# A change to a kernel

A Trainium2 kernel in Tile. Each change is traced through the code before it is run; then its result is given, and at the end why.

## The inputs

From the reference program:

~~~python
kernel_name = 'mk_flamingo_gated_d1_seqx_r8_ae8b08'
~~~

The reference program's inputs, by name, type and shape:

~~~text
x: float32 [128, 64, 128]
ctx_1024: float32 [128, 64, 128]
mask_BxS2_ik0: int32 [128, 64]
g_xattn: float32 [1]
g_ffn: float32 [1]
L0_xattn_WQ: float32 [128, 128]
L0_xattn_WK: float32 [128, 128]
L0_xattn_WV: float32 [128, 128]
L0_xattn_WO: float32 [128, 128]
L0_ffn_gate_w: float32 [8, 128]
L0_ffn_gate_b: float32 [8]
L0_ffn_w1: float32 [8, 128, 128]
L0_ffn_b1: float32 [8, 128]
L0_ffn_w3: float32 [8, 128, 128]
L0_ffn_b3: float32 [8, 128]
L0_ffn_w2: float32 [8, 128, 128]
L0_ffn_b2: float32 [8, 128]
L0_ffn_ws1: float32 [256, 128]
L0_ffn_bs1: float32 [256]
L0_ffn_ws3: float32 [256, 128]
L0_ffn_bs3: float32 [256]
L0_ffn_ws2: float32 [128, 256]
L0_ffn_bs2: float32 [128]
~~~

## The kernel

This version passes the check below.

~~~python
import math
from contextlib import ExitStack
import numpy as np
import concourse.bass as bass
import concourse.tile as tile
from concourse import mybir
F32 = mybir.dt.float32
FR = mybir.dt.float32r
BF = mybir.dt.bfloat16
HP = mybir.dt.float16
I32 = mybir.dt.int32
AF = mybir.ActivationFunctionType
ALU = mybir.AluOpType
AX = mybir.AxisListType
PSUM = bass.MemoryType.PSUM
DRAM = bass.MemoryType.DRAM
NB, S, D = 128, 64, 128
T = NB * S
CB = 8
CT = CB * S
NCH = NB // CB
ST = 2 * CT
NPAIR = 28
ROW = 132
DUMP = 8 * 128
QSC = 16.0
BIG = 60000.0
def constants():
    p = np.arange(128)
    q32 = p % 32
    eye = np.eye(128, dtype=np.float32)
    f, h = {}, {}
    f["ident"] = eye
    f["rsel"] = q32[:, None] == q32[None, :]
    f["rexp"] = (p[:, None] // 32) == np.arange(4)[None, :]
    f["negi"] = -eye
    f["rev"] = (8 - np.arange(8))[None, :] * np.ones((128, 1))
    f["iota"] = p[:, None]
    pr = [(a, b) for a in range(8) for b in range(a + 1, 8)]
    f["elo"] = np.array([a for a, b in pr])[None, :] * np.ones((128, 1))
    f["ehi"] = np.array([b for a, b in pr])[None, :] * np.ones((128, 1))
    f["inv"] = np.full((128, 128), 1.0 / 128.0)
    r = np.arange(128)
    f["osel"] = ((r % 16)[:, None] == np.arange(16)[None, :]) & (r[:, None] < 48)
    f["pc3"] = np.stack([(r >= 1), (r >= 2)], 1)
    f["pc"] = np.stack([(r >= 16), (r >= 32)], 1)
    same = (p[:, None] // 32) == (p[None, :] // 32)
    tri = q32[:, None] > q32[None, :]
    h["fdiag"] = np.where(same & tri, -BIG, 0.0)
    h["irep"] = np.where(q32[:, None] == (np.arange(512)[None, :] % 32), BIG, 0.0)
    kk = np.arange(CT)[None, :] % 64
    k32 = np.arange(32)
    h2 = {}
    h2["frep"] = np.tile(np.where(k32[:, None] > k32[None, :], -BIG, 0.0), (1, CT // 32))
    h2["krep"] = np.where(kk - 32 == k32[:, None], BIG, 0.0)
    h["lstr"] = p[:, None] < p[None, :]
    h["ones"] = np.ones((128, 128))
    off, packs = {}, {}
    for nm, d, dt in (("cf", f, np.float32), ("ch", h, np.float16), ("cm", h2, np.float16)):
        o = 0
        for k, v in d.items():
            off[k] = (nm, o, v.shape[1])
            o += v.shape[1]
        packs[nm] = np.ascontiguousarray(np.concatenate([v.astype(dt) for v in d.values()], 1))
    i = np.zeros((128, 64 + 8), np.int32)
    i[:, :64] = np.arange(64)[None, :] * 128 + p[:, None]
    i[:, 64:] = T + np.arange(8)[None, :] * 128 + p[:, None]
    packs["ci"] = i
    return packs, off
PACKS, OFF = constants()
CENT = np.eye(128, dtype=np.float32) - np.float32(1.0 / 128.0)
OPT = {}
class K:
    def __init__(s, ctx, tc, A, nch):
        s.ctx, s.tc, s.nc, s.A, s.nch = ctx, tc, tc.nc, A, nch
        e = ctx.enter_context
        s.cp = e(tc.tile_pool(name="cp", bufs=1))
        s.dr = e(tc.tile_pool(name="dr", bufs=2, space=DRAM))
        s.steps = {}
        s.st = {c: {} for c in range(nch)}
        s.sx = {e: {} for e in range(nch // 2)}
        s.mvs, s.kins = {}, {}
    def at(s, n, f):
        s.steps.setdefault(n, []).append(f)
    def const(s, n):
        if n == "cent":
            return s.w3[:, 2]
        nm, o, w = OFF[n]
        return s.packs[nm][:, o:o + w]
    def masks(s, i):
        fr, kr = OFF["frep"], OFF["krep"]
        q = s.nc.scalar.dma_start if i == 0 else (lambda a, b: s.sync(a, b, 0))
        q(s.Kx[i][96:128].rearrange("p a b t -> p (a b) t"),
                    s.A["cm"][:, kr[1]:kr[1] + kr[2]].unsqueeze(1).to_broadcast([32, 16, CT]))
        q(s.Qs[i][96:128], s.A["cm"][:, fr[1]:fr[1] + fr[2]].unsqueeze(1).to_broadcast([32, 4, CT]))
    def setup(s):
        nc, A, cp, tp = s.nc, s.A, s.cp, s.tp
        s.Qs, s.Kx, s.Vx, s.oh = [], [], [], []
        for i in range(2):
            s.Qs.append(s.kp.tile([128, 4, CT], HP, tag=f"Qs{i}", name=f"Qs{i}"))
            s.Kx.append(s.kp.tile([128, 4, 4, CT], HP, tag=f"Kx{i}", name=f"Kx{i}"))
            s.Vx.append(s.kp.tile([128, 2 * CB, 4, 36], F32, tag=f"Vx{i}", name=f"Vx{i}"))
            s.oh.append(s.kp.tile([48, 16, 32], BF, tag=f"oh{i}", name=f"oh{i}"))
        s.packs = {}
        s.w3 = cp.tile([128, 3, 128], F32, name="w3s")
        s.packs["cf"] = cp.tile([128, PACKS["cf"].shape[1]], F32, name="cf")
        s.packs["ch"] = cp.tile([128, PACKS["ch"].shape[1]], HP, name="ch")
        s.wts = cp.tile([128, 3, 128], F32, name="wts3")
        s.wv, s.wo, s.wop = s.wts[:, 0], s.wts[:, 1], s.wts[:, 2]
        mi = tp.tile([128, 256], I32, name="mi")
        g2 = tp.tile([128, 2], F32, name="g2")
        m3 = tp.tile([48, 8, 32], I32, name="m3")
        s.load_c(0, 1)
        nc.scalar.dma_start(s.w3, A["wqk"].rearrange("w p d -> p w d"))
        s.load_c(0, 2)
        s.load_x(0)
        s.masks(0)
        nc.sync.dma_start(s.wts, A["wvo"].rearrange("w p d -> p w d"))
        nc.sync.dma_start(s.packs["cf"], A["cf"])
        nc.sync.dma_start(s.packs["ch"], A["ch"])
        nc.sync.dma_start(mi, A["maskT"])
        nc.sync.dma_start(g2, A["g2"])
        nc.sync.dma_start(m3, A["mask3"])
        kv = s.Kx[0].rearrange("p a b t -> p (a b t)").bitcast(F32)
        nc.vector.memset(kv[0:96, 0:2560], 0.0)
        nc.gpsimd.memset(kv[0:96, 2560:4096], 0.0)
        s.vinit(0)
        s.wqc = cp.tile([128, 128], F32, name="wqc")
        s.proj(0, "k")
        s.qkout(0, "k")
        wps = s.po.tile([128, 512], F32, tag="po", name="wps")
        nc.tensor.matmul(wps[:, :128], s.w3[:, 2], s.w3[:, 0], start=True, stop=True)
        nc.vector.tensor_copy(s.wqc, wps[:, :128])
        s.proj(0, "q")
        s.qkout(0, "q")
        s.kin(0)
        s.qin(0)
        s.vproj(0)
        s.vout(0)
        s.vin(0)
        for R in range(4):
            s.stats1(0, R)
        s.rstd(-2)
        s.scale(0)
        s.negb = cp.tile([128, 128], FR, name="negb")
        nc.vector.tensor_copy(s.negb, s.const("negi"))
        s.nm = cp.tile([128, 256], F32, name="nm")
        nc.vector.tensor_scalar(s.nm, mi, 0.0, 1.0 / (math.sqrt(8.0) * QSC * QSC), ALU.is_equal, ALU.mult)
        s.scale2(0)
        s.tg = cp.tile([128, 2], F32, name="tg")
        nc.scalar.activation(s.tg, g2, AF.Tanh)
        s.ones3 = cp.tile([3, 128], BF, name="ones3")
        nc.vector.memset(s.ones3, 1.0)
        s.mf = cp.tile([48, 8, 32], F32, name="mf")
        nc.vector.tensor_scalar(s.mf, m3, 0.0, None, ALU.not_equal)
        s.meanfix(0)
    def vinit(s, i):
        s.nc.gpsimd.memset(s.Vx[i], 0.0)
        for g in range(4):
            s.nc.gpsimd.memset(s.Vx[i][g * 32:g * 32 + 32, :, g, 32:36], 1.0)
    def setup2(s):
        nc = s.nc
        s.masks(1)
        kv = s.Kx[1].rearrange("p a b t -> p (a b t)").bitcast(F32)
        with s.tc.issue_after(s.rx0):
            nc.gpsimd.memset(kv[0:96], 0.0)
            s.vinit(1)
    def load_c(s, c, part=3):
        st = s.st[c]
        for i, (n, a) in enumerate((("cT", "ctxT"), ("xT", "xT"))):
            if part >> i & 1:
                st[n] = s.io.tile([128, CT], F32, tag=n, name=f"{n}{c}")
                s.sync(st[n], s.A[a][:, c * CT:(c + 1) * CT], c - 3)
    def sync(s, dst, src, after=None):
        k = max([a for a in s.kins if after is not None and a <= max(after, 0)], default=None)
        with (ExitStack() if k is None else s.tc.issue_after(s.kins[k])):
            return s.nc.sync.dma_start(dst, src)
    def load_x(s, e):
        st = s.sx[e]
        st["x"] = s.io.tile([128, 8, 128], F32, tag="x", name=f"x{e}", bufs=3)
        s.sync(st["x"], s.A["x"][e * ST:(e + 1) * ST, :].rearrange("(t p) d -> p t d", p=128), 2 * e - 4)
    def proj(s, c, o):
        nc, st = s.nc, s.st[c]
        n, w = ("xT", s.wqc) if o == "q" else ("cT", s.w3[:, 1])
        oh = st[o + "h"] = s.wk.tile([128, CT], HP, tag=o + "h", name=f"{o}h{c}")
        ol = st[o + "l"] = s.wk.tile([128, CT], HP, tag=o + "l", name=f"{o}l{c}")
        p = s.pp.tile([128, 512], F32, tag="pm", name=f"p{o}{c}")
        nc.tensor.matmul(p, w, st[n], start=True, stop=True)
        f = s.wk.tile([128, 512], F32, tag="pf", name=f"f{o}{c}")
        nc.scalar.activation(f, p, AF.Copy, scale=QSC)
        nc.scalar.activation(oh, p, AF.Copy, scale=QSC)
        (nc.gpsimd if c else nc.vector).tensor_tensor(ol, f, oh, ALU.subtract)
    def vproj(s, c):
        nc, st = s.nc, s.st[c]
        st["v"] = s.wk.tile([128, 4, 128], F32, tag="v", name=f"v{c}")
        p = s.pp.tile([128, 4, 128], F32, tag="pm", name=f"pv{c}")
        for j in range(4):
            nc.tensor.matmul(p[:, j], st["cT"][:, j * 128:(j + 1) * 128], s.wv, start=True, stop=True, skip_group_check=True)
        nc.scalar.copy(st["v"], p)
    def qkout(s, c, o):
        st = s.st[c]
        d = st[o + "d"] = s.dr.tile([4, 3, 32, CT], HP, tag=o + "d", name=f"{o}d{c}")
        for part, n in enumerate("hhl" if o == "q" else "hlh"):
            s.nc.sync.dma_start(d[:, part], st[o + n])
    def vout(s, c):
        st = s.st[c]
        st["vd"] = s.dr.tile([4, 128, 128], F32, tag="vd", name=f"vd{c}")
        s.nc.sync.dma_start(st["vd"].rearrange("t p c -> p t c"), st["v"])
    def kin(s, c):
        kx = s.Kx[c % 2]
        for h in range(4):
            k = s.nc.sync.dma_start(kx[h * 24:h * 24 + 24, :, h, :], s.st[c]["kd"][h].rearrange("a (d g) t -> (a d) g t", g=4))
        s.kins[c] = k.ins
    def qin(s, c):
        s.nc.sync.dma_start(s.Qs[c % 2][0:96], s.st[c]["qd"].rearrange("h a (d g) t -> (h a d) g t", g=4))
    def vin(s, c):
        for g in range(4):
            s.nc.sync.dma_start(s.Vx[c % 2][g * 32:(g + 1) * 32, :, g, 0:32],
                                s.st[c]["vd"].rearrange("t (x k) (g c) -> k (t x) g c", k=32, g=4)[:, :, g, :])
    def mv(s, i):
        if i not in s.mvs:
            s.mvs[i] = s.sm.tile([128, 2, 8, 2], F32, tag="mv", name=f"mv{i}", bufs=3)
        return s.mvs[i]
    def stats1(s, e, R):
        if OPT.get("st1act", 0) and e:
            nc, st = s.nc, s.sx[e]
            if R == 0:
                st["m1"] = s.sm.tile([128, 2, 8], F32, tag="m1", name=f"m1{e}")
            m, sl = st["m1"], slice(R * 2, R * 2 + 2)
            jk = s.sm.tile([128, 128], F32, tag="jk", name=f"jk{e}{R}", bufs=1)
            for t in range(R * 2, R * 2 + 2):
                nc.scalar.activation(jk, st["x"][:, t], AF.Copy, accum_out=m[:, 0, t:t + 1])
            nc.gpsimd.tensor_scalar(m[:, 0, sl], m[:, 0, sl], -1.0 / 128, None, ALU.mult)
            for t in range(R * 2, R * 2 + 2):
                nc.scalar.activation(jk, st["x"][:, t], AF.Square, bias=m[:, 0, t:t + 1], accum_out=m[:, 1, t:t + 1])
            nc.gpsimd.tensor_scalar(s.mv(e - 2)[:, 0, sl, 1], m[:, 1, sl], 1.0 / 128, None, ALU.mult)
            return
        s.stats(s.sx[e]["x"], s.mv(e - 2)[:, 0], R, f"a{e}")
    def stats2(s, e, R):
        s.stats(s.sx[e]["x1"], s.mv(e)[:, 1], R, f"b{e}")
    def stats(s, src, mv, R, nm):
        for j in range(R * 2, R * 2 + 2):
            bn = s.sm.tile([128, 6], F32, tag="bn" + nm[0], name=f"bn{nm}{j}")
            s.nc.vector.bn_stats(bn, src[:, j, :])
            s.nc.vector.bn_aggr(mv[:, j, :], bn)
    def rstd(s, i):
        V = s.nc.vector
        sl = slice(0 if i + 2 < s.nch // 2 else 1, 2 if i >= 0 else 1)
        n = sl.stop - sl.start
        v = s.mv(i)[:, sl, :, 1]
        tl = lambda t, dt=F32: s.sm.tile([128, 2, 8], dt, tag="rs" + t, name=f"rs{t}{i}")[:, sl]
        h, gi, y, a = tl("h"), tl("g", I32), tl("y"), tl("a")
        V.tensor_scalar(h, v, 1e-5, 0.5, ALU.add, ALU.mult)
        V.tensor_scalar(gi, h.bitcast(I32), 1, None, ALU.arith_shift_right)
        V.tensor_scalar(y.bitcast(I32), gi, -1.0, float(0x5F3759DF - 0x400000 - 2**31), ALU.mult, ALU.add)
        for _ in range(3):
            V.tensor_tensor(a, y, y, ALU.mult)
            V.tensor_tensor(a, a, h, ALU.mult)
            V.scalar_tensor_tensor(y, a, 1.5, y, ALU.subtract, ALU.mult)
        if sl.start == 0:
            s.sx[i + 2]["r1"] = y[:, 0]
        if sl.stop == 2:
            s.sx[i]["r2"] = y[:, n - 1]
    def scale(s, e):
        nc, st = s.nc, s.sx[e]
        st["rx"] = s.sm.tile([128, 8, 4], F32, tag="rx", name=f"rx{e}")
        i = nc.gpsimd.tensor_tensor(st["rx"], st["r1"].unsqueeze(2).to_broadcast([128, 8, 4]),
                                s.const("rexp").unsqueeze(1).to_broadcast([128, 8, 4]), ALU.mult)
        if e == 0:
            s.rx0 = i.ins
    def scale2(s, e):
        nc, st = s.nc, s.sx[e]
        p = s.pp.tile([128, 512], F32, tag="pm", name=f"psc{e}")
        nc.tensor.matmul(p[:, :32], s.const("rsel"), st["rx"].rearrange("p a b -> p (a b)"), start=True, stop=True)
        st["sc"] = s.sm.tile([128, 32], F32, tag="sc", name=f"sc{e}")
        nc.vector.tensor_tensor(st["sc"], p[:, :32], s.nm[:, e * 32:(e + 1) * 32], ALU.mult)
    def meanfix(s, c):
        nc, st, sx = s.nc, s.st[c], s.sx[c // 2]
        cs = s.sm.tile([128, 16], F32, tag="cs", name=f"cs{c}")
        (nc.gpsimd if OPT.get("mfp", 0) else nc.vector).tensor_reduce(cs, st["cT"].rearrange("p (a k) -> p a k", k=32), AX.X, ALU.add)
        if c % 2 == 0:
            sx["cd"] = s.sm.tile([128, 16], F32, tag="cd", name=f"cd{c}")
        cv = cs.rearrange("p (b h) -> p b h", h=2)
        nc.gpsimd.tensor_tensor(sx["cd"][:, (c % 2) * 8:(c % 2) * 8 + 8], cv[:, :, 1], cv[:, :, 0], ALU.subtract)
    def meanfix2(s, e):
        nc, st = s.nc, s.sx[e]
        p = s.pp.tile([128, 512], F32, tag="pm", name=f"pmf{e}")
        nc.tensor.matmul(p[:, :16], s.wv, st["cd"], start=True, stop=True)
        st["vm"] = s.sm.tile([128, 3, 16], F32, tag="vm", name=f"vm{e}")
        nc.scalar.activation(st["vm"], p[:, :16].unsqueeze(1).to_broadcast([128, 3, 16]), AF.Copy, scale=1.0 / 64.0)
    def meanfix3(s, e):
        nc, st = s.nc, s.sx[e]
        p2 = s.pp.tile([128, 512], F32, tag="pm", name=f"pmg{e}")
        nc.tensor.matmul(p2[:48, :128], st["vm"].rearrange("p a b -> p (a b)"), s.wo, start=True, stop=True)
        tl = lambda t, dt: s.sm.tile([48, 128], dt, tag=t, name=f"{t}{e}", bufs=1)
        w, h1, t1, h2 = tl("w", F32), tl("h1", BF), tl("t1", F32), tl("h2", BF)
        nc.scalar.copy(w, p2[:48, :128])
        pc = s.const("pc")
        nc.gpsimd.tensor_copy(h1, w)
        nc.gpsimd.tensor_scalar(t1, h1, pc[:48, 0:1], None, ALU.mult)
        nc.gpsimd.tensor_tensor(t1, t1, w, ALU.subtract)
        nc.gpsimd.tensor_copy(h2, t1)
        st["w3"] = s.sm.tile([48, 128], BF, tag="w3", name=f"w3{e}")
        nc.gpsimd.tensor_scalar(w, h2, pc[:48, 1:2], None, ALU.mult)
        nc.gpsimd.tensor_tensor(st["w3"], w, t1, ALU.subtract)
    def onehot(s, e):
        s.nc.gpsimd.tensor_tensor(s.oh[e % 2],
                                  s.const("osel")[:48].unsqueeze(2).to_broadcast([48, 16, 32]),
                                  s.mf[:, e, :].unsqueeze(1).to_broadcast([48, 16, 32]), ALU.mult)
    def unit(s, n):
        return n // 6, (n // 3) % 2, n % 3
    def S_(s, n):
        nc = s.nc
        c, Q, u = s.unit(n)
        st = s.st[c]
        qs, kx = s.Qs[c % 2], s.Kx[c % 2]
        p = s.ps.tile([128, 512], F32, tag="S", name=f"S{n}")
        if u == 0:
            for b in range(4):
                t = (Q * 4 + b) * 64
                for g in range(4):
                    nc.tensor.matmul(p[g * 32:g * 32 + 32, b * 128:b * 128 + 128], qs[0:96, g, t:t + 32],
                                     kx[0:96, g, :, t:t + 32], start=(b == 0), stop=False, skip_group_check=True,
                                     tile_position=(0, g * 32))
            nc.tensor.matmul(p, s.const("fdiag"), s.const("irep"), start=False, stop=False, skip_group_check=True)
        else:
            for bb in range(2):
                t = (Q * 4 + (u - 1) * 2 + bb) * 64
                for g in range(4):
                    nc.tensor.matmul(p[g * 32:g * 32 + 32, bb * 256:bb * 256 + 256], qs[:, g, t + 32:t + 64],
                                     kx[:, g, :, t:t + 64], start=(bb == 0), stop=False, skip_group_check=True,
                                     tile_position=(0, g * 32))
        h = 16 if u == 0 else 8
        mx = s.sm.tile([128, 16], FR, tag="mx", name=f"mx{n}", bufs=4)
        nc.vector.tensor_reduce(mx[:, :h], p.rearrange("p (h k) -> p h k", h=h), AX.X, ALU.max)
        st["S", Q, u] = p, mx
    def X_(s, n):
        nc = s.nc
        c, Q, u = s.unit(n)
        st = s.st[c]
        p, mx = st["S", Q, u]
        h = 16 if u == 0 else 8
        nc.tensor.matmul(p, s.negb, mx[:, :h].unsqueeze(2).to_broadcast([128, h, 512 // h]), start=False, stop=True, skip_group_check=True)
        if u < 2:
            for n in ("E", "T"):
                st[n, Q, u] = s.wk.tile([128, 4, 4, 32 + 32 * u], F32, tag=f"{n}{u}", name=f"{n}{u}{c}_{Q}")
        E = st["E", Q, min(u, 1)]
        for b in (range(4) if u == 0 else range(2 * u - 2, 2 * u)):
            k = (((c % 2) * 2 + Q) * 2 + (u > 0)) * 4 + b
            sc = s.sx[c // 2]["sc"][:, k:k + 1]
            src = p[:, b * 128:(b + 1) * 128] if u == 0 else p[:, (b % 2) * 256:(b % 2 + 1) * 256]
            nc.scalar.activation(E[:, b], src.rearrange("p (h k) -> p h k", h=4), AF.Exp, scale=sc)
    def T_(s, c, Q, u):
        st = s.st[c]
        f = lambda n: st[n, Q, min(u, 1)].rearrange("p a b c -> p (a b c)")[:, max(u - 1, 0) * 512:max(u - 1, 0) * 512 + 512]
        s.nc.vector.transpose(f("T"), f("E"))
    def AV(s, c, Q, hf):
        nc, st = s.nc, s.st[c]
        vx, ET = s.Vx[c % 2], st["T", Q, hf]
        if hf == 0:
            st["a", Q] = s.pa.tile([128, 2, 4, 36], F32, tag="A", name=f"A{c}_{Q}")
        a = st["a", Q]
        for h in range(4):
            for kb in range(hf + 1):
                for b in range(4):
                    v = vx[:, (Q * 4 + b) * 2 + kb].rearrange("p g c -> p (g c)")[:, h::4]
                    nc.tensor.matmul(a[b * 32:b * 32 + 32, hf, h], ET[:, b, h, kb * 32:kb * 32 + 32], v,
                                     start=(hf == 0 and h == 0), stop=(hf == 1 and kb == 1 and h == 3),
                                     skip_group_check=True, tile_position=(0, b * 32))
    def N_(s, e, R):
        nc, sx = s.nc, s.sx[e]
        a = s.st[e * 2 + R // 2]["a", R % 2].rearrange("p t h (g c) -> p (t h g) c", c=9)
        r = s.sm.tile([128, 32], F32, tag="rc", name=f"rc{e}_{R}")
        nc.vector.reciprocal(r, a[:, :, 8])
        sx["An", R] = s.wk.tile([128, 2, 128], F32, tag="An", name=f"An{e}_{R}")
        nc.vector.tensor_tensor(sx["An", R].rearrange("p t (w c) -> p (t w) c", c=8), a[:, :, 0:8],
                                r.unsqueeze(2).to_broadcast([128, 32, 8]), ALU.mult)
    def Y_(s, e, R):
        nc, sx = s.nc, s.sx[e]
        p = sx["po", R] = s.po.tile([128, 4, 128], F32, tag="po", name=f"po{e}_{R}")
        for j in range(2):
            nc.tensor.transpose(p[:, j], sx["An", R][:, j], s.const("ident"))
        sx["AT", R] = s.wk.tile([128, 2, 128], F32, tag="AT", name=f"AT{e}_{R}")
        nc.scalar.copy(sx["AT", R], p[:, 0:2])
    def W_(s, e, R):
        nc, st = s.nc, s.sx[e]
        p = st["po", R]
        for j in range(2):
            nc.tensor.matmul(p[:, 2 + j], st["AT", R][:, j], s.wop, start=(j == 0), stop=(j == 1), skip_group_check=True)
        nc.tensor.matmul(p[:, 2], s.oh[e % 2][:, R * 4:R * 4 + 4].rearrange("p b q -> p (b q)"), st["w3"], start=False, stop=True, skip_group_check=True)
        if R == 0:
            st["x1"] = s.wk.tile([128, 8, 128], F32, tag="x1", name=f"x1{e}", bufs=2)
        sl = slice(R * 2, R * 2 + 2)
        nc.vector.scalar_tensor_tensor(st["x1"][:, sl], p[:, 2:4], s.tg[:, 0:1], st["x"][:, sl], ALU.mult, ALU.add)
    def norm2(s, e):
        nc, st = s.nc, s.sx[e]
        r = st["r2"]
        nb = s.sm.tile([128, 8], F32, tag="nb", name=f"nb{e}")
        nc.vector.scalar_tensor_tensor(nb, s.mv(e)[:, 1, :, 0], -1.0, r, ALU.mult, ALU.mult)
        nc.vector.tensor_scalar(nb, nb, 1.0, None, ALU.add)
        st["rw"] = s.wk.tile([128, 8, ROW], F32, tag="rw", name=f"rw{e}", bufs=3)
        for t in range(8):
            nc.scalar.activation(st["rw"][:, t, 0:128], st["x1"][:, t], AF.Identity, bias=nb[:, t:t + 1], scale=r[:, t:t + 1])
    def xpose(s, e, hf):
        nc, st = s.nc, s.sx[e]
        if hf == 0:
            st["xf"] = s.wk.tile([128, ST], F32, tag="xf", name=f"xf{e}")
        p = s.po.tile([128, 4, 128], F32, tag="po", name=f"pt{e}{hf}")
        for j in range(4):
            nc.tensor.transpose(p[:, j], st["rw"][:, hf * 4 + j, 0:128], s.const("ident"))
        nc.scalar.copy(st["xf"][:, hf * 512:hf * 512 + 512], p.rearrange("p a b -> p (a b)"))
    def logits(s, G, e):
        nc, st = s.nc, s.sx[e]
        i = G.index(e)
        p = s.po.tile([128, 512], F32, tag="po", name=f"pg{e}")
        for t in range(8):
            nc.tensor.matmul(p[:, t * 8:t * 8 + 8], st["xf"][:, t * 128:(t + 1) * 128], s.gw, start=True, stop=True, skip_group_check=True)
        if i == 0:
            s.sx[G[0]]["l"] = s.sm.tile([128, 64 * len(G)], F32, tag="gl", name=f"gl{e}", bufs=2)
        nc.scalar.copy(s.sx[G[0]]["l"][:, i * 64:i * 64 + 64], p[:, :64])
    def gate(s, G):
        e = G[0]
        nc, st = s.nc, s.sx[e]
        V = nc.vector
        nt = 8 * len(G)
        tl = lambda n, w=8 * nt, dt=F32: s.sm.tile([128, w], dt, tag="g" + n, name=f"g{n}{e}", bufs=1)
        v8 = lambda t: t.rearrange("p (t e) -> p t e", e=8)
        b8 = lambda t: t.unsqueeze(2).to_broadcast([128, nt, 8])
        l = st["l"]
        eq, oh1, l2, oh2, dx = tl("eq"), tl("o1"), tl("l2"), tl("o2"), tl("dx", 9 * nt)
        m1, k1, m2, k2 = tl("m1", nt), tl("k1", nt), tl("m2", nt), tl("k2", nt)
        rev = s.const("rev").unsqueeze(1).to_broadcast([128, nt, 8])
        V.tensor_reduce(m1, v8(l), AX.X, ALU.max)
        V.tensor_tensor(v8(eq), v8(l), b8(m1), ALU.is_equal)
        V.tensor_tensor(v8(eq), v8(eq), rev, ALU.mult)
        V.tensor_reduce(k1, v8(eq), AX.X, ALU.max)
        V.tensor_tensor(v8(oh1), v8(eq), b8(k1), ALU.is_equal)
        V.scalar_tensor_tensor(l2, oh1, -1e30, l, ALU.mult, ALU.add)
        V.tensor_reduce(m2, v8(l2), AX.X, ALU.max)
        V.tensor_tensor(v8(eq), v8(l2), b8(m2), ALU.is_equal)
        V.tensor_tensor(v8(eq), v8(eq), rev, ALU.mult)
        V.tensor_reduce(k2, v8(eq), AX.X, ALU.max)
        V.tensor_tensor(v8(oh2), v8(eq), b8(k2), ALU.is_equal)
        V.tensor_tensor(oh1, oh1, oh2, ALU.add)
        V.tensor_tensor(v8(dx[:, :8 * nt]), v8(l), b8(m1), ALU.subtract)
        V.tensor_tensor(dx[:, 8 * nt:], m2, m1, ALU.subtract)
        nc.scalar.activation(dx, dx, AF.Exp)
        z, w2, sw = tl("z", nt), tl("w2", nt), tl("sw", nt)
        V.tensor_reduce(z, v8(dx[:, :8 * nt]), AX.X, ALU.add)
        V.reciprocal(z, z)
        V.tensor_scalar(z, z, s.tg[:, 1:2], None, ALU.mult)
        V.tensor_tensor(w2, z, dx[:, 8 * nt:], ALU.mult)
        V.tensor_tensor(sw, k1, k2, ALU.is_lt)
        V.tensor_tensor(m1, w2, z, ALU.subtract)
        V.tensor_tensor(sw, sw, m1, ALU.mult)
        for i, q in enumerate(G):
            rw, f = s.sx[q]["rw"], slice(i * 8, i * 8 + 8)
            V.tensor_tensor(rw[:, :, 128], z[:, f], sw[:, f], ALU.add)
            V.tensor_tensor(rw[:, :, 129], w2[:, f], sw[:, f], ALU.subtract)
            nc.gpsimd.tensor_copy(rw[:, :, 130].bitcast(I32), s.packs["ci"][:, q * 8:q * 8 + 8])
            nc.gpsimd.memset(rw[:, :, 131], 0.0)
        ph = s.sm.tile([128, nt, NPAIR], HP, tag="ph", name=f"ph{e}")
        m = v8(oh1)
        o = 0
        for a in range(7):
            n = 7 - a
            nc.gpsimd.tensor_tensor(ph[:, :, o:o + n], m[:, :, a + 1:8], m[:, :, a:a + 1].to_broadcast([128, nt, n]), ALU.mult)
            o += n
        st["ph"] = ph
    def route(s, G):
        e, nt = G[0], 8 * len(G)
        nc, st = s.nc, s.sx[e]
        V = nc.vector
        R = s.rt
        ph = st["ph"]
        p = s.po.tile([128, nt + 1, NPAIR], F32, tag="po", name=f"pp{e}")
        one = s.const("ones")
        nc.tensor.matmul(p[:, 1:], one, ph[:, 0:1].to_broadcast([128, nt, NPAIR]), start=True, stop=False, skip_group_check=True)
        for t in range(1, nt):
            nc.tensor.matmul(p[:, t + 1:], one, ph[:, t:t + 1].to_broadcast([128, nt - t, NPAIR]), start=False, stop=False, skip_group_check=True)
        nc.tensor.matmul(p[:, 0:nt], s.const("lstr"), ph, start=False, stop=True, skip_group_check=True)
        pr = s.sm.tile([128, nt + 1, NPAIR], F32, tag="rp", name=f"rp{e}", bufs=1)
        nc.scalar.copy(pr, p)
        p = pr
        tl = lambda n, w=NPAIR, dt=F32: s.sm.tile([128, w], dt, tag="r" + n, name=f"r{n}{e}", bufs=1)
        cn, ov, ni, n = tl("cn"), tl("ov"), tl("ni", dt=I32), tl("n")
        cmc, dab, bc, np_, en = tl("cmc"), tl("dab"), tl("bc"), tl("np"), tl("en")
        V.tensor_tensor(cmc, R["cap"], R["c"], ALU.subtract)
        V.tensor_tensor(cn, R["c"], p[:, nt], ALU.add)
        V.tensor_tensor(ov, p[:, nt], cmc, ALU.subtract)
        V.tensor_scalar(ni, ov, 127.0, 0.0, ALU.add, ALU.max)
        V.tensor_scalar(ni, ni, 7, None, ALU.arith_shift_right)
        V.tensor_copy(n, ni)
        sa, sb = R["sa"], R["sb"]
        V.tensor_copy(sa[:, 16:], n)
        for k in (1, 2, 4, 8, 16):
            V.tensor_tensor(sb[:, 16:], sa[:, 16:], sa[:, 16 - k:16 - k + NPAIR], ALU.add)
            sa, sb = sb, sa
        V.scalar_tensor_tensor(np_, sa[:, 16:], R["na"], n, ALU.add, ALU.subtract)
        bb = tl("bb")
        V.scalar_tensor_tensor(bb, np_, 128.0, R["cap"], ALU.mult, ALU.subtract)
        V.tensor_tensor(dab, R["A"], bb, ALU.subtract)
        V.tensor_tensor(bc, bb, R["c"], ALU.add)
        b8 = lambda t: t.unsqueeze(1).to_broadcast([128, nt, NPAIR])
        ad = s.sm.tile([128, nt, NPAIR], F32, tag="rad", name=f"rad{e}", bufs=1)
        lt = s.sm.tile([128, nt, NPAIR], F32, tag="rlt", name=f"rlt{e}", bufs=1)
        V.tensor_tensor(lt, p[:, 0:nt], b8(cmc), ALU.is_lt)
        V.tensor_tensor(ad, p[:, 0:nt], b8(bc), ALU.add)
        nc.gpsimd.tensor_tensor(lt, lt, b8(dab), ALU.mult)
        nc.gpsimd.tensor_tensor(ad, ad, lt, ALU.add)
        nc.gpsimd.tensor_tensor(ad, ad, ph, ALU.mult)
        sl = tl("sl", nt)
        V.tensor_reduce(sl, ad, AX.X, ALU.add)
        st["slot"] = s.sm.tile([128, nt], I32, tag="slot", name=f"slot{e}")
        V.tensor_copy(st["slot"], sl)
        V.scalar_tensor_tensor(en, n, 0.0, dab, ALU.is_gt, ALU.mult)
        V.tensor_tensor(R["A"], R["A"], en, ALU.subtract)
        V.tensor_tensor(en, np_, n, ALU.add)
        ge = tl("ge")
        V.tensor_scalar(ge, np_, s.const("iota"), None, ALU.is_le)
        V.scalar_tensor_tensor(ge, en, s.const("iota"), ge, ALU.is_gt, ALU.mult)
        V.tensor_tensor(R["own"], R["own"], ge, ALU.add)
        V.tensor_copy(R["c"], cn)
        V.scalar_tensor_tensor(R["cap"], n, 128.0, R["cap"], ALU.mult, ALU.add)
        V.tensor_tensor(R["na"], R["na"], sa[:, 16 + NPAIR - 1:16 + NPAIR], ALU.add)
    def scatter(s, G, e):
        nc, st = s.nc, s.sx[e]
        o = G.index(e) * 8
        slot = s.sx[G[0]]["slot"]
        for t in range(8):
            i = nc.gpsimd.indirect_dma_start(out=s.xb[:, :], out_offset=bass.IndirectOffsetOnAxis(ap=slot[:, o + t:o + t + 1], axis=0),
                                             in_=st["rw"][:, t], in_offset=None)
            s.tc.declare_no_dep(i.ins, group="rows", reason="every token has a slot of its own")
            s.tc.add_to_no_dep_group("rows", i.ins)
    def setup3(s):
        nc, A, cp = s.nc, s.A, s.cp
        s.packs["ci"] = cp.tile([128, 72], I32, name="ci")
        s.sync(s.packs["ci"], A["ci"], 0)
        gw = s.tp.tile([128, 8], F32, name="gwr")
        gb = s.tp.tile([1, 8], F32, name="gbr")
        s.sync(gw, A["gwT"], 0)
        s.sync(gb, A["gate_b"].rearrange("(o n) -> o n", o=1), 0)
        p = s.pp.tile([128, 512], F32, tag="pm", name="pgw")
        nc.tensor.matmul(p[:, :8], s.const("cent"), gw, start=True, stop=False)
        nc.tensor.matmul(p[:, :8], s.const("inv")[0:1], gb, start=False, stop=True)
        s.gw = cp.tile([128, 8], F32, name="gw")
        nc.scalar.copy(s.gw, p[:, :8])
        s.rt = {k: cp.tile([128, w], F32, tag="rt" + k, name="rt" + k)
                for k, w in (("c", NPAIR), ("cap", NPAIR), ("A", NPAIR), ("own", NPAIR), ("na", 1), ("sa", 16 + NPAIR), ("sb", 16 + NPAIR))}
        for t in s.rt.values():
            nc.gpsimd.memset(t, 0.0)
        pad = s.wk.tile([128, 8, ROW], F32, tag="rw", name="pad", bufs=3)
        nc.gpsimd.memset(pad, 0.0)
        nc.gpsimd.tensor_copy(pad[:, :, 130].bitcast(I32), s.packs["ci"][:, 64:72])
        s.NP = (s.nch * CT + NPAIR * 127) // 128
        s.xb = s.dr.tile([s.NP * 128, ROW], F32, name="xb", bufs=1)
        s.pad = pad
    def prefill(s, i):
        if i < s.NP:
            n = min(8, s.NP - i)
            s.sync(s.xb[i * 128:(i + n) * 128].rearrange("(j p) w -> p j w", p=128), s.pad[:, :n], 1 + i // 40)
        else:
            s.sync(s.A["out"][T:T + DUMP].rearrange("(j p) w -> p j w", p=128), s.pad[:, :, 0:128], 2)
    def shared_w(s):
        nc, A, cp = s.nc, s.A, s.cp
        wr = s.wk.tile([128, 512], F32, tag="pf", name="swr")
        br = s.wk.tile([1, 512], F32, tag="sbr", name="sbr", bufs=1)
        b2 = s.sm.tile([48, 128], F32, tag="w", name="sb2f", bufs=1)[0:3]
        s.sw2 = cp.tile([128, 2, 128], F32, name="sw2")
        s.sync(wr, A["ws13T"], 1)
        s.sync(br, A["bs13"], 1)
        s.sync(s.sw2, A["ws2T"].rearrange("(f p) d -> p f d", p=128), 1)
        s.sync(b2, A["bs2"].rearrange("(o n) -> o n", o=1).to_broadcast([3, 128]), 1)
        p = s.pp.tile([128, 512], F32, tag="pm", name="psw")
        nc.tensor.matmul(p, s.const("cent"), wr, start=True, stop=False)
        nc.tensor.matmul(p, s.const("inv")[0:1], br, start=False, stop=True)
        s.swh = cp.tile([128, 512], FR, name="swh")
        s.swl = cp.tile([128, 512], FR, name="swl")
        for m in range(2):
            w = slice(m * 256, m * 256 + 256)
            nc.scalar.activation(s.swh[:, w], p[:, w], AF.Copy, scale=1.0 - 0.5 * m)
            nc.vector.scalar_tensor_tensor(s.swl[:, w], p[:, w], 1.0 - 0.5 * m, s.swh[:, w].bitcast(F32), ALU.mult, ALU.subtract)
        s.sb3 = cp.tile([3, 128], BF, name="sb3")
        h1, t1, h2 = [s.sm.tile([48, 128], d, tag=t, name=f"sb{t}", bufs=1)[0:3] for t, d in (("h1", BF), ("t1", F32), ("h2", BF))]
        pc = s.const("pc3")[0:3]
        nc.vector.tensor_copy(h1, b2)
        nc.vector.scalar_tensor_tensor(t1, h1, pc[:, 0:1], b2, ALU.mult, ALU.subtract)
        nc.vector.tensor_copy(h2, t1)
        nc.vector.scalar_tensor_tensor(s.sb3, h2, pc[:, 1:2], t1, ALU.mult, ALU.subtract)
    def shs(s, e, hf):
        nc, st = s.nc, s.sx[e]
        xs = st["xf"][:, hf * 512:hf * 512 + 512]
        h = st["sh", hf] = s.wk.tile([128, 512], FR, tag="sh", name=f"sh{e}{hf}")
        l = st["sl", hf] = s.wk.tile([128, 512], FR, tag="sl", name=f"sl{e}{hf}")
        nc.scalar.copy(h, xs)
        nc.gpsimd.tensor_tensor(l, xs, h.bitcast(F32), ALU.subtract)
    def sha(s, e, hf, f):
        nc, st = s.nc, s.sx[e]
        h, l = st["sh", hf], st["sl", hf]
        pp = []
        for m in range(2):
            w = slice(m * 256 + f * 128, m * 256 + f * 128 + 128)
            p = s.po.tile([128, 512], F32, tag="po", name=f"sa{e}{hf}{f}{m}")
            nc.tensor.matmul(p, s.swh[:, w], h, start=True, stop=False)
            nc.tensor.matmul(p, s.swh[:, w], l, start=False, stop=False)
            nc.tensor.matmul(p, s.swl[:, w], h, start=False, stop=True)
            pp.append(p)
        a = s.wk.tile([128, 512], F32, tag="sg", name=f"sg{e}{hf}{f}")
        nc.scalar.activation(a, pp[0], AF.Tanh, scale=0.5)
        g = st["hh", hf, f] = s.wk.tile([128, 512], F32, tag=f"hh{f}", name=f"shh{e}{hf}{f}", bufs=1)
        nc.vector.scalar_tensor_tensor(a, a, 1.0, pp[0], ALU.add, ALU.mult)
        nc.scalar.copy(g, pp[1])
        nc.gpsimd.tensor_tensor(g, a, g, ALU.mult)
    def shz(s, e, hf):
        nc, st = s.nc, s.sx[e]
        z = s.po.tile([128, 4, 128], F32, tag="po", name=f"sz{e}{hf}")
        for t in range(4):
            for f in range(2):
                nc.tensor.matmul(z[:, t], st["hh", hf, f][:, t * 128:(t + 1) * 128], s.sw2[:, f], start=(t == 0 and f == 0), stop=False, skip_group_check=True)
        nc.tensor.matmul(z, s.ones3, s.sb3.unsqueeze(1).to_broadcast([3, 4, 128]), start=False, stop=True, skip_group_check=True)
        sl = slice(hf * 4, hf * 4 + 4)
        x1 = st["x1"][:, sl]
        nc.vector.scalar_tensor_tensor(x1, z, s.tg[:, 1:2], x1, ALU.mult, ALU.add)
        c = e * 2 + hf
        nc.sync.dma_start(s.A["out"][c * CT:(c + 1) * CT].rearrange("(t p) d -> p t d", p=128), x1)
    def routed_all(s):
        nc, A, tc = s.nc, s.A, s.tc
        E = mybir.EngineType
        with ExitStack() as x:
            cp = x.enter_context(tc.tile_pool(name="rcp", bufs=1, reuse_waits="tile"))
            wk = x.enter_context(tc.tile_pool(name="rwk", bufs=3, reuse_waits="tile"))
            px = x.enter_context(tc.tile_pool(name="rpx", bufs=2, space=PSUM, reuse_waits="tile"))
            ident = s.const("ident")
            wr = cp.tile([128, 2048], F32, name="rwr")
            br = cp.tile([1, 2048], F32, name="rbr")
            wh = cp.tile([128, 2048], FR, name="rwh")
            wl = cp.tile([128, 2048], FR, name="rwl")
            w2 = cp.tile([128, 1024], F32, name="rw2")
            b2 = cp.tile([128, 1024], F32, name="rb2")
            nc.sync.dma_start(wr, A["w13T"])
            nc.sync.dma_start(br, A["b13"])
            nc.sync.dma_start(w2.rearrange("p (e d) -> p e d", e=8), A["w2T"].rearrange("e p d -> p e d"))
            nc.sync.dma_start(b2, A["b2"].rearrange("(o e) d -> o (e d)", o=1).to_broadcast([128, 1024]))
            for j in range(4):
                w = slice(j * 512, j * 512 + 512)
                p = px.tile([128, 512], F32, tag="a", name=f"prw{j}")
                nc.tensor.matmul(p, s.const("cent"), wr[:, w], start=True, stop=False)
                nc.tensor.matmul(p, s.const("inv")[0:1], br[:, w], start=False, stop=True)
                nc.scalar.copy(wh[:, w], p)
                nc.vector.tensor_tensor(wl[:, w], p, wh[:, w].bitcast(F32), ALU.subtract)
            ep = cp.tile([128, 2], F32, name="rep")
            tmp = cp.tile([128, NPAIR], F32, name="rtmp")
            for j, n in enumerate(("elo", "ehi")):
                nc.vector.tensor_tensor(tmp, s.rt["own"], s.const(n), ALU.mult)
                nc.vector.tensor_reduce(ep[:, j:j + 1], tmp, AX.X, ALU.add)
            p = px.tile([128, 512], F32, tag="x", name="pep", bufs=1)
            for j in range(2):
                nc.tensor.transpose(p[0:1, j * 128:(j + 1) * 128], ep[:, j:j + 1], ident)
            et = cp.tile([1, 128, 2], I32, name="ret")
            nc.vector.tensor_copy(et.rearrange("p i j -> p j i"), p[0:1, :256].rearrange("p (j i) -> p j i", j=2))
            adds = []
            for g in range(0, s.NP, 4):
                n = min(4, s.NP - g)
                pg = wk.tile([128, 4, ROW], F32, tag="pg", name=f"pg{g}")
                nc.sync.dma_start(pg[:, :n], s.xb[g * 128:(g + n) * 128].rearrange("(j p) w -> p j w", p=128))
                _, ee = nc.values_load_multi_w_load_instructions(
                    et[0:1, g:g + n].rearrange("p i j -> p (i j)"), engines=(E.PE, E.DVE), min_val=0, max_val=7,
                    skip_runtime_bounds_check_because="an expert's number, one of eight by construction")
                p = px.tile([128, 4, 128], F32, tag="x", name=f"px{g}", bufs=1)
                for i in range(n):
                    nc.tensor.transpose(p[:, i], pg[:, i, 0:128], ident)
                xh = wk.tile([128, 4, 128], FR, tag="xh", name=f"xh{g}")
                xl = wk.tile([128, 4, 128], FR, tag="xl", name=f"xl{g}")
                nc.scalar.copy(xh[:, :n], p[:, :n])
                nc.vector.tensor_tensor(xl[:, :n], p[:, :n], xh[:, :n].bitcast(F32), ALU.subtract)
                for i in range(n):
                    r, q = pg[:, i], g + i
                    a = px.tile([128, 2, 2, 128], F32, tag="a", name=f"pa{q}")
                    for j in range(2):
                        w = bass.ds(ee[i * 2 + j] * 256, 256)
                        for k, (u, v) in enumerate(((xh, wh), (xl, wh), (xh, wl))):
                            nc.tensor.matmul(a[:, j], u[:, i], v[:, w], start=(k == 0 and j == 0), stop=(k == 2), skip_group_check=True)
                    sg = wk.tile([128, 2, 128], F32, tag="sg", name=f"sg{q}")
                    nc.scalar.activation(sg, a[:, :, 0], AF.Silu)
                    h = wk.tile([128, 2, 128], F32, tag="h", name=f"h{q}")
                    for j in range(2):
                        nc.vector.scalar_tensor_tensor(h[:, j], a[:, j, 1], r[:, 128 + j:129 + j], sg[:, j], ALU.mult, ALU.mult)
                    ht = px.tile([128, 2, 128], F32, tag="ht", name=f"pht{q}")
                    for j in range(2):
                        nc.tensor.transpose(ht[:, j], h[:, j], ident)
                    hs = wk.tile([128, 2, 128], F32, tag="hs", name=f"hs{q}")
                    nc.scalar.copy(hs, ht)
                    y = px.tile([128, 128], F32, tag="y", name=f"py{q}")
                    for j in range(2):
                        nc.tensor.matmul(y, hs[:, j], w2[:, bass.ds(ee[i * 2 + j] * 128, 128)], start=(j == 0), stop=(j == 1))
                    o1 = wk.tile([128, 128], F32, tag="o1", name=f"o1{q}")
                    o2 = wk.tile([128, 128], F32, tag="o2", name=f"o2{q}", bufs=8)
                    nc.vector.scalar_tensor_tensor(o1, b2[:, bass.ds(ee[i * 2] * 128, 128)], r[:, 128:129], y, ALU.mult, ALU.add)
                    nc.vector.scalar_tensor_tensor(o2, b2[:, bass.ds(ee[i * 2 + 1] * 128, 128)], r[:, 129:130], o1, ALU.mult, ALU.add)
                    ins = nc.gpsimd.indirect_dma_start(out=A["out"][:, :], out_offset=bass.IndirectOffsetOnAxis(ap=r[:, 130:131].bitcast(I32), axis=0),
                                                       in_=o2, in_offset=None, compute_op=ALU.add)
                    for z in adds[-7:]:
                        tc.declare_no_dep(ins.ins, z, reason="rows of different tokens")
                    adds.append(ins.ins)
    def plan(s):
        L = lambda f, *a: (lambda: f(*a))
        N = s.nch * 6
        NE = s.nch // 2
        at = s.at
        P = dict(T=2, AV=3, N=3, Y=4, W=5, st=5, rs=6, n2=6, xp=8, lg=9, ga=10, ro=13, sc=15, sh=9, shd=6, f1=3, z=5,
                 S2=-8, S3=4, pf=6, sw=8, x1=-2, lx=22, s1=18, scl=6, oh=2, mf=1,
                 lc=18, pk=12, pq=11, ko=11, qo=10, vp=9, vo=8, mn=8, ki=7, qi=7, vi=4)
        P.update({k: v for k, v in OPT.items() if k in P})
        for n in range(N):
            c, Q, u = s.unit(n)
            at(n, L(s.S_, n))
            at(n + 1, L(s.X_, n))
            at(n + P["T"], L(s.T_, c, Q, u))
            if u != 1:
                at(n + P["AV"], L(s.AV, c, Q, u // 2))
            if u == 2:
                e, R = c // 2, (c % 2) * 2 + Q
                at(n + P["N"], L(s.N_, e, R))
                at(n + P["Y"], L(s.Y_, e, R))
                at(n + P["W"], L(s.W_, e, R))
                at(n + P["st"], L(s.stats2, e, R))
        for e in range(NE):
            b = e * 12 + 11
            at(b + P["rs"], L(s.rstd, e))
            at(b + P["n2"], L(s.norm2, e))
            at(b + P["xp"], L(s.xpose, e, 0))
            at(b + P["xp"], L(s.xpose, e, 1))
            G = [e & ~1, e | 1] if (e | 1) < NE - 2 else [e]
            at(b + P["lg"], L(s.logits, G, e))
            if e == G[-1]:
                at(b + P["ga"], L(s.gate, G))
                at(b + P["ro"], L(s.route, G))
                for q in G:
                    at(b + P["sc"], L(s.scatter, G, q))
            for hf in range(2):
                v = b + P["sh"] + P["shd"] * hf
                at(v, L(s.shs, e, hf))
                at(v + 1, L(s.sha, e, hf, 0))
                at(v + P["f1"], L(s.sha, e, hf, 1))
                at(v + P["z"], L(s.shz, e, hf))
            v = e * 12
            if e:
                at(max(v - P["lx"], P["x1"]), L(s.load_x, e))
                for R in range(4):
                    at(max(v - P["s1"] + R, P["x1"] + 2 + R), L(s.stats1, e, R))
                at(v - P["scl"], L(s.scale, e))
                at(v - P["scl"] + 2, L(s.scale2, e))
                at(v - P["oh"], L(s.onehot, e))
            at(v + P["mf"], L(s.meanfix2, e))
            at(v + P["mf"] + 1, L(s.meanfix3, e))
        if NE > 1:
            at(P["x1"] + 6, L(s.rstd, -1))
        for c in range(1, s.nch):
            v = c * 6
            at(v - P["lc"], L(s.load_c, c))
            at(v - P["pk"], L(s.proj, c, "k"))
            at(v - P["pq"], L(s.proj, c, "q"))
            at(v - P["ko"], L(s.qkout, c, "k"))
            at(v - P["qo"], L(s.qkout, c, "q"))
            at(v - P["vp"], L(s.vproj, c))
            at(v - P["vo"], L(s.vout, c))
            at(v - P["mn"], L(s.meanfix, c))
            at(v - P["ki"], L(s.kin, c))
            at(v - P["qi"], L(s.qin, c))
            at(v - P["vi"], L(s.vin, c))
        at(P["S2"], L(s.setup2))
        at(P["S3"], L(s.setup3))
        NP = (s.nch * CT + NPAIR * 127) // 128
        for k, i in enumerate([*range(0, NP, 8), NP]):
            at(P["pf"] + k, L(s.prefill, i))
        at(P["sw"], L(s.shared_w))
    def run(s):
        with ExitStack() as x:
            e = x.enter_context
            s.ps = e(s.tc.tile_pool(name="ps", bufs=OPT.get("ps", 3), space=PSUM))
            s.pa = e(s.tc.tile_pool(name="pa", bufs=1, space=PSUM))
            s.pp = e(s.tc.tile_pool(name="pp", bufs=1, space=PSUM))
            s.po = e(s.tc.tile_pool(name="po", bufs=OPT.get("po", 3), space=PSUM))
            s.kp = e(s.tc.tile_pool(name="kp", bufs=1))
            s.io = e(s.tc.tile_pool(name="io", bufs=2))
            s.wk = e(s.tc.tile_pool(name="wk", bufs=2))
            s.sm = e(s.tc.tile_pool(name="sm", bufs=2))
            with s.tc.tile_pool(name="tp", bufs=1) as s.tp:
                s.setup()
                s.onehot(0)
                s.plan()
                for n in sorted(s.steps):
                    for f in s.steps[n]:
                        f()
        s.routed_all()
def body(nc, tc, nch=NCH, **A):
    with ExitStack() as ctx:
        K(ctx, tc, A, nch).run()
def layout(i):
    g = {n[7:] if n.startswith("L0_ffn_") else n: np.asarray(v) for n, v in i.items()}
    WQ, WK, WV, WO = [g["L0_xattn_" + n] for n in ("WQ", "WK", "WV", "WO")]
    x, c, m = g["x"].reshape(T, D), g["ctx_1024"].reshape(T, D), g["mask_BxS2_ik0"]
    a = dict(x=x.reshape(32, 4, 2, 32, D).transpose(0, 2, 1, 3, 4).reshape(T, D), xT=x.T, ctxT=c.T, mask=m, maskT=np.tile(m.reshape(8, 4, 4, 2, 32).transpose(4, 0, 1, 3, 2).reshape(32, 256), (4, 1)), mask3=np.tile(m.reshape(8, 16, 64)[:, :, :32].transpose(1, 0, 2), (3, 1, 1)),
             g2=np.tile(np.concatenate([g["g_xattn"], g["g_ffn"]])[None, :], (128, 1)))
    a["wqk"] = np.stack([w.reshape(128, 4, 4, 8).transpose(0, 2, 3, 1).reshape(128, 128) for w in (WQ, WK)] + [CENT])
    o4 = WO.reshape(4, 4, 8, 128)
    a["wvo"] = np.stack([WV.reshape(128, 4, 4, 8).transpose(0, 1, 3, 2).reshape(128, 128),
                         o4.transpose(0, 2, 1, 3).reshape(128, 128), o4.transpose(1, 0, 2, 3).reshape(128, 128)])
    a["gwT"], a["gate_b"] = g["gate_w"].T, g["gate_b"]
    a["ws13T"] = np.concatenate([g["ws1"].T, g["ws3"].T], 1)
    a["bs13"] = np.concatenate([g["bs1"], g["bs3"]])[None, :]
    a["ws2T"], a["bs2"] = g["ws2"].T, g["bs2"]
    a["w13T"] = np.stack([g["w1"], g["w3"]], 1).reshape(2048, 128).T
    a["b13"] = np.stack([g["b1"], g["b3"]], 1).reshape(1, 2048)
    a["w2T"], a["b2"] = g["w2"].transpose(0, 2, 1), g["b2"]
    a = {n: np.ascontiguousarray(v) for n, v in a.items()}
    a.update(PACKS)
    return a
def unlay(o):
    return o[:T].reshape(32, 2, 4, 32, D).transpose(0, 2, 1, 3, 4).reshape(NB, S, D)
def kernel(**inputs):
    import concourse.bacc as bacc
    from concourse.bass_utils import run_bass_kernel_spmd
    nc = bacc.Bacc("TRN2", target_bir_lowering=False, num_devices=1)
    arrays, aps = {}, {}
    for n, v in layout(inputs).items():
        arrays[f"in_{n}_dram"] = v
        aps[n] = nc.dram_tensor(f"in_{n}_dram", v.shape, mybir.dt.from_np(v.dtype), kind="ExternalInput").ap()
    aps["out"] = nc.dram_tensor("out_0_dram", (T + DUMP, D), F32, kind="ExternalOutput").ap()
    with tile.TileContext(nc, schedule_with_timeline_sim=True) as tc:
        body(nc, tc, **aps)
    r = run_bass_kernel_spmd(nc, [arrays], core_ids=[0])
    return unlay(r.results[0]["out_0_dram"])
~~~

## The check

Each version is built for the chip and then run in the instruction-level simulator with its race detector on. The run must end, and the outputs must be finite and agree with the reference within bounds. A version can fail by a data race, a semaphore race, a deadlock, NaN or inf, wrong values, a read of memory that it has not written, or a refusal by the build. The simulator fills memory that was never written with NaN and refuses most reads of bytes that still belong to an earlier tile. Tile gives a tile its slot at its first write; tiles of one tag take their slots in the order in which the code first writes them, while other ready work may be reordered; a deadlock over slots is found when the kernel is built.

## Change 1, to the kernel above

~~~diff
--- before.py
+++ after.py
@@ -587,6 +587,17 @@
         nc.vector.scalar_tensor_tensor(t1, h1, pc[:, 0:1], b2, ALU.mult, ALU.subtract)
         nc.vector.tensor_copy(h2, t1)
         nc.vector.scalar_tensor_tensor(s.sb3, h2, pc[:, 1:2], t1, ALU.mult, ALU.subtract)
+    def park(s, e):
+        st = s.sx[e]
+        for n in ("xf", "x1"):
+            st[n + "d"] = s.dr.tile([128, ST], F32, name=f"{n}d{e}", bufs=1)
+            s.nc.sync.dma_start(st[n + "d"], st[n] if n == "xf" else st[n].rearrange("p a b -> p (a b)"))
+    def unpark(s, e):
+        st = s.sx[e]
+        st["xf"] = s.wk.tile([128, ST], F32, tag="xf", name=f"xg{e}")
+        st["x1"] = s.wk.tile([128, 8, 128], F32, tag="x1", name=f"xh{e}", bufs=2)
+        for n in ("xf", "x1"):
+            s.nc.sync.dma_start(st[n] if n == "xf" else st[n].rearrange("p a b -> p (a b)"), st[n + "d"])
     def shs(s, e, hf):
         nc, st = s.nc, s.sx[e]
         xs = st["xf"][:, hf * 512:hf * 512 + 512]
@@ -707,7 +718,7 @@
         N = s.nch * 6
         NE = s.nch // 2
         at = s.at
-        P = dict(T=2, AV=3, N=3, Y=4, W=5, st=5, rs=6, n2=6, xp=8, lg=9, ga=10, ro=13, sc=15, sh=9, shd=6, f1=3, z=5,
+        P = dict(T=2, AV=3, N=3, Y=4, W=5, st=5, rs=6, n2=6, xp=8, lg=9, ga=10, ro=13, sc=15, sh=9, shd=6, df=2, dd=5, dl=3, f1=3, z=5,
                  S2=-8, S3=4, pf=6, sw=8, x1=-2, lx=22, s1=18, scl=6, oh=2, mf=1,
                  lc=18, pk=12, pq=11, ko=11, qo=10, vp=9, vo=8, mn=8, ki=7, qi=7, vi=4)
         P.update({k: v for k, v in OPT.items() if k in P})
@@ -737,8 +748,14 @@
                 at(b + P["ro"], L(s.route, G))
                 for q in G:
                     at(b + P["sc"], L(s.scatter, G, q))
+            late = NE - 1 - e if e < NE - 1 and e >= NE - 1 - OPT.get("ndef", 3) else 0
+            w = b + P["sh"]
+            if late:
+                at(b + P["xp"], L(s.park, e))
+                w = NE * 12 - 1 + P["df"] + late * P["dd"]
+                at(w - P["dl"], L(s.unpark, e))
             for hf in range(2):
-                v = b + P["sh"] + P["shd"] * hf
+                v = w + P["shd"] * hf
                 at(v, L(s.shs, e, hf))
                 at(v + 1, L(s.sha, e, hf, 0))
                 at(v + P["f1"], L(s.sha, e, hf, 1))
~~~

### Trace

1. The diff, hunk by hunk.
 - `park(e)`: two DRAM tiles `xfd{e}` and `x1d{e}` of `[128, 1024]` F32 from pool `dr` with `bufs=1`, and two DMAs on the sync queue that read `xf` and `x1`.
 - `unpark(e)`: a fresh `xf`-tag tile (`xg{e}`, pool `wk`, two slots), a fresh `x1`-tag tile (`xh{e}`, `bufs=2`), and two sync DMAs back. `st["xf"]` and `st["x1"]` are rebound.
 - `P` gains `df=2, dd=5, dl=3`.
 - `plan`: for some `e`, `park` at `b + xp`, `unpark` at `w - dl`, and the shared-expert steps start at `w` instead of `b + sh`.

2. Which `e` are moved. NB=128 and CB=8 give NCH=16, so NE=8. `OPT = {}`, so `ndef` is 3. The test `e < 7 and e >= 4` picks e=4, 5, 6 with `late` = 3, 2, 1. With `w = 96 - 1 + 2 + 5*late`:
 - e=6: w=102, unpark 99.
 - e=5: w=107, unpark 104.
 - e=4: w=112, unpark 109.
 - e=7 is not late: b=95, w=104.

3. Park contents. Are `xf` and `x1` whole when `park` reads them? `park` is appended at `b+8`, after both `xpose` calls of that step, so `xf` is written in full. The last `W_` of e runs at `12e+11+5 = b+5`, so `x1` is whole too. `st[n + "d"]` is read by `unpark` under the same key, 67→109, 79→104, 91→99. `x1` is `[128, 8, 128]`, rearranged to `[128, 1024]`, which matches ST=2*512=1024. DRAM-to-SBUF and SBUF-to-DRAM copies in F32 on sync are legal with no cast. This closes; Tile tracks the write and the later read of each DRAM tile.

4. Other readers of the old tiles. `logits(G, 4)` at 68, `logits(G, 5)` at 80 and `logits([6], 6)` at 92 look up `st["xf"]` before any `unpark` rebinds it. `norm2` reads `x1` at `b+6`, earlier than `park`. No reader picks up a wrong name.

5. Steps of the tail, hand-run. Within one step the calls listed here run in order of e.
 - 99: `unpark(6)`.
 - 102: `shs(6,0)`.
 - 103: `sha(6,0,0)`; `xpose(7,0)`, `xpose(7,1)`.
 - 104: `unpark(5)`; `logits([7],7)`, `shs(7,0)`.
 - 105: `sha(6,0,1)`; `gate`, `sha(7,0,0)`.
 - 107: `shs(5,0)`; `shz(6,0)`; `sha(7,0,1)`.
 - 108: `sha(5,0,0)`; `shs(6,1)`; `route`.
 - 109: `unpark(4)`; `sha(6,1,0)`; `shz(7,0)`.
 - 110: `sha(5,0,1)`; `shs(7,1)`.

6. Slots of tag `xf` (`s.wk` has `bufs=2`). First-write order is ... xf5 (79), xf6 (91), xg6 (99), xf7 (103), xg5 (104), xg4 (109).
 - xg6 takes the slot of xf5, whose readers are xpose's consumers: `logits` at 80 and `park(5)` at 79. Free.
 - xf7 takes the slot of xf6, with readers `park(6)` at 91 and `logits` at 92. Free.
 - xg5 needs xg6 or xf7 to be released. xg6 is read by `shs(6,0)` (102) and `shs(6,1)` (108). xf7 is read by `logits` (104), `shs(7,0)` (104) and `shs(7,1)` (110).

 So at step 104 three tiles want two slots, and the earliest release lies in code written later, at 108.

7. Is that late release reachable? Being later in the code is not itself fatal, since ready work may be reordered. The question is whether `shs(6,1)` or `shs(7,1)` can run before xg5 is written. Each does
 `h = st["sh", hf] = s.wk.tile([128, 512], FR, tag="sh", ...)`
 followed by `nc.scalar.copy(h, xs)`. That copy is the first write of an `sh` tile. First-write order of tag `sh` is: sh60 (102), sh70 (104), sh50 (107), sh61 (108), sh71 (110). The `sl` tile has the same order.

8. Can sh50 be written? Its slot is obtainable: sh60 is last read by `sha(6,0,1)` at 105, and that call needs only `hh1`, `po` and `sg` tiles that come before. But the data of `nc.scalar.copy(h, xs)` in `shs(5,0)` comes from `st["xf"]`, rebound by `unpark(5)` to xg5. The copy cannot run until the DMA into xg5 has run.

9. The chain then closes on itself:
 - the DMA into xg5 waits for a slot of tag `xf`, thus for `shs(6,1)` or `shs(7,1)` to finish reading;
 - either of those begins with the first write of sh61 or sh71;
 - tag `sh` is first written in code order, so both come after sh50;
 - sh50 is written from xg5.

 A free second `sh` slot does not help, because the tag order holds regardless. Could some other `xf` tile give up its slot instead? At that point the only holders are xg6 and xf7, and `shs(.,1)` still has to read a half of each. No.

10. Is the same present in tag `x1` (`bufs=2`)? Order: x1_6 (82), x1_7 (94), xh6 (99), xh5 (104). x1_7 takes the slot of x1_5, freed by `park(5)`; xh6 takes that of x1_6, freed by `park(6)`. xh5 needs `shz(6,1)` at 113 or `shz(7,1)` at 115 to finish, while `shz(5,0)` at 112 reads xh5. That adds a second inversion: its PSUM tile sz50 would stay held in one of three `po` slots until xh5 arrives. That alone need not close a cycle, but the `xf`/`sh` chain is already stuck.

11. The tags `hh0` and `hh1` with `bufs=1`. `sha(7,0,0)` at 105 writes `hh0` while `shz(6,0)` at 107 still has to read e=6's. The waiting `po` tile is one of three, so `shz(6,0)` can take another slot and release it. The inversion of `sha(7,0,0)` and `shz(6,0)` is survivable by itself.

12. SBUF and PSUM sums are unchanged, since the new on-chip tiles use existing tags and shapes; only DRAM grows. No new operand breaks an engine rule.

13. Weighing. Park and unpark carry the right data, and no race is visible. The certain fault on every schedule is the cycle over slots: xg5 → release of xg6 or xf7 → sh61 or sh71 → sh50 → xg5. It is met when the kernel is scheduled, before any simulation. The forecast is a deadlock found by the build.

Verdict before the run: it deadlocks (chance of passing: 5 in 100).

### Result

The version deadlocked.

~~~text
DeadlockException: Deadlock detected!
Tile xh5_6966 (needed by I-6968, InstDMACopy from kernel.py::600) is waiting for a slot of tag 'x1' of pool 'wk' (bufs=2); all of that tag's slots are held by x17_6448, xh6_6893.
Tile xg5_6965 (needed by I-6967, InstDMACopy from kernel.py::600) is waiting for a slot of tag 'xf' of pool 'wk' (bufs=2); all of that tag's slots are held by xf7_6952, xg6_6892.
If the tiles on a line above must be live at the same time, raise bufs= for their tag or give some of them another tag.
  line 847, in kernel: with tile.TileContext(nc, schedule_with_timeline_sim=True) as tc:
~~~

## Trying a fix

Steps 6 to 9 found it: xg5 waits while xf7 and xg6 hold both `xf` slots; the `x1` line, xh5 behind x17 and xh6, is step 10's. `df=2, dd=5` overlaps twelve-step blocks, so the repair spaces them as `df=9, dd=12`.

~~~diff
--- before.py
+++ after.py
@@ -719,5 +719,5 @@
         NE = s.nch // 2
         at = s.at
-        P = dict(T=2, AV=3, N=3, Y=4, W=5, st=5, rs=6, n2=6, xp=8, lg=9, ga=10, ro=13, sc=15, sh=9, shd=6, df=2, dd=5, dl=3, f1=3, z=5,
+        P = dict(T=2, AV=3, N=3, Y=4, W=5, st=5, rs=6, n2=6, xp=8, lg=9, ga=10, ro=13, sc=15, sh=9, shd=6, df=9, dd=12, dl=3, f1=3, z=5,
                  S2=-8, S3=4, pf=6, sw=8, x1=-2, lx=22, s1=18, scl=6, oh=2, mf=1,
                  lc=18, pk=12, pq=11, ko=11, qo=10, vp=9, vo=8, mn=8, ki=7, qi=7, vi=4)
~~~

Block 7 covers steps 104 to 115; 6, 5 and 4 start at 116, 128 and 140, with unparks at 113, 125 and 137. xg5 follows `shs(7,1)` at 110, xh5 follows `shz(7,1)` at 115, and xh4 follows `shz(6,1)` at 127. The `sh`, `hh0` and `hh1` uses also become serial. No on-chip tile is added. A fault beyond the deadlock, in the DRAM round trip, remains the smaller risk. Chance of passing: 90 in 100.

The patched version passed the check.

The pass confirms that with the blocks spaced twelve steps apart no wait over `xf` or `x1` closes; it does not show which of `df=9` and `dd=12` was needed, and nothing was run on a chip. The patch cures the fault and keeps `park`, `unpark` and three deferred blocks. It gives up their overlap, in code order, with each other and with block 7. An `OPT` entry for `df` or `dd` could bring it back.

## Why change 1 failed

The rule that decides the case is the one the check states: tiles of one tag are first written in code order. A tile waits for ever when every slot of its tag is held for a read that stands behind that tile. Here `xg6` and `xf7` held both `xf` slots for `shs(6,1)` and `shs(7,1)`, which stand behind `xg5` through the order of tag `sh`. Before the change each `e` wrote one `xf` tile, and `w` did not exist: the blocks started at `b + P["sh"]`, twelve steps apart, so one block's `shs` calls came before the next block's.

On a chip. The build stops while the instructions are being ordered, so no program exists and nothing reaches a chip.

The trace in hindsight. Steps 6 to 9 decided it. Step 10 said of `x1` "That alone need not close a cycle"; the message shows that `xh5` waits too, but not whether that wait would deadlock without the `xf` one. The patched version spaces both tags at once, so its pass settles neither that nor step 11's `hh` inversion. Step 10 misplaces two first writes: `W_` with `R == 0` first writes `x1` at 79 for e=6 and at 91 for e=7, not at 82 and 94; the order of the four tiles is unchanged. Step 5's list leaves out steps 100 and 101 and, in its rows, `Y_(7, 3)` at 99 and `scatter` for e=7 at 110; neither of these two calls writes a tile of tag `xf`, `x1` or `sh`.

To carry over. When a change delays work and reloads its inputs into a tag with few slots, list that tag's first writes in code order and check, for each tile that must wait, that at least one slot is freed by accesses none of which needs that tile first, whether through data, through another tag's order or held slots, or through any other order between them.
